# A change to a kernel

A Trainium2 kernel in raw Bass. Each change is traced through the code before it is run; then its result is given, and at the end why.

## The inputs

From the reference program:

~~~python
kernel_name = 'mk_perceiver_d1_seqx_r4_973fd2'
~~~

The reference program's inputs, by name, type and shape:

~~~text
x: float32 [16, 64, 512]
ctx_1024: float32 [16, 1601, 256]
L0_xattn_Wq: float32 [512, 512]
L0_xattn_bq: float32 [512]
L0_xattn_Wk: float32 [256, 512]
L0_xattn_bk: float32 [512]
L0_xattn_Wv: float32 [256, 512]
L0_xattn_bv: float32 [512]
L0_xattn_Wkv_dca: float32 [256, 1024]
L0_xattn_bkv_dca: float32 [1024]
L0_xattn_qn_w: float32 [32]
L0_xattn_qn_b: float32 [32]
L0_xattn_kn_w: float32 [32]
L0_xattn_kn_b: float32 [32]
L0_xattn_kn_dca_w: float32 [32]
L0_xattn_kn_dca_b: float32 [32]
L0_xattn_Wo: float32 [512, 512]
L0_xattn_bo: float32 [512]
L0_attn_Wq: float32 [512, 512]
L0_attn_Wk: float32 [512, 128]
L0_attn_Wv: float32 [512, 128]
L0_attn_Wo: float32 [512, 512]
L0_ffn_w_gate_router: float32 [8, 512]
L0_ffn_w_gate_proj: float32 [8, 192, 512]
L0_ffn_w_up_proj: float32 [8, 192, 512]
L0_ffn_w_down_proj: float32 [8, 512, 192]
~~~

## The kernel

This version passes the check below. Parts that the changes do not touch are left out, as marked.

~~~python
from contextlib import ExitStack
import concourse.bass as bass
from concourse import mybir
ALU = mybir.AluOpType
ACT = mybir.ActivationFunctionType
AX_X = mybir.AxisListType.X
F32 = mybir.dt.float32
F32R = mybir.dt.float32r
U32 = mybir.dt.uint32
I32 = mybir.dt.int32
P = 128
B, SQ, D = 16, 64, 512
SK, DC, DCA = 1601, 256, 16
H, HD = 16, 32
T = B * SQ
NT = T // P
KD = D // P
KC = DC // P
SM = SK - DCA
CH = -(-SM // P)
LAST = CH - 1
LM = SM - LAST * P
DCA_ROW = 64
PAIRS = H // 2
GROUPS = H // 4
VW1 = HD + 1
VBUFS = 4
KV = 4
E_, F = 8, 192
EP = 4
EW = 2 * F
EC = EW // P
SCALE = HD ** -0.5
LN_EPS = 1e-5
HEAD_EPS = 1e-6
MASKED = -1e30
SAFE_SCORE = 70.0
TABLES = "natural_log_exp_and_others"
def head_view(ap):
    return ap.rearrange("p (h d) -> p h d", d=HD)
def spread(ap, n):
    return ap.unsqueeze(2).to_broadcast([ap.shape[0], ap.shape[1], n])
class Sems:
    def __init__(self, nc, ctx, phase):
        self.nc, self.ctx, self.phase, self.made = nc, ctx, phase, {}
    def __getitem__(self, name):
        if name not in self.made:
            self.made[name] = self.ctx.enter_context(self.nc.semaphore(f"{self.phase}_{name}"))
        return self.made[name]
def transposes(pe, bank, src, ident, n=KD):
    for k in range(n):
        last = pe.transpose(bank[:, k * P:(k + 1) * P], src[:, k * P:(k + 1) * P], ident)
    return last
def product(pe, bank, lhs, rhs):
    n = rhs.shape[1]
    for k in range(n):
        last = pe.matmul(bank, lhs[:, k, :], rhs[:, k, :], start=(k == 0), stop=(k == n - 1))
    return last
def split_product(pe, bank, terms, exact=()):
    todo = list(exact)
    for lhi, llo, rhi, rlo in terms:
        todo += [(lhi, rhi), (lhi, rlo), (llo, rhi)]
    for n, (lhs, rhs) in enumerate(todo):
        last = pe.matmul(bank, lhs, rhs, start=(n == 0), stop=(n == len(todo) - 1))
    return last
def rsqrt_seed(nc, act, seed, log, v, eps, done, count):
    nc.scalar.activation(log, v, ACT.Ln, bias=eps).then_inc(done, 1)
    act.wait_ge(done, count)
    return nc.scalar.activation(seed, log, ACT.Exp, scale=-0.5)
def rsqrt_refine(nc, dve, out, tmp, v, eps, seed, first, second, count):
    nc.vector.scalar_tensor_tensor(out=tmp, in0=v, scalar=eps, in1=seed, op0=ALU.add, op1=ALU.mult).then_inc(first, 1)
    dve.wait_ge(first, count)
    nc.vector.scalar_tensor_tensor(out=tmp, in0=tmp, scalar=-0.5, in1=seed, op0=ALU.mult, op1=ALU.mult).then_inc(second, 1)
    dve.wait_ge(second, count)
    return nc.vector.scalar_tensor_tensor(out=out, in0=tmp, scalar=1.5, in1=seed, op0=ALU.add, op1=ALU.mult)
EARLY = 2
def early_buffer(c):
    return c % 2
LANDING = ((0, 4), (4, 8), (8, CH))
def load_context(sp, io, g, b, free=None):
    for n, (lo, hi) in enumerate(LANDING):
        end = min(hi * P, SM)
        if free:
            free(hi - 1)
        sp.dma_start(g.y[:, :, lo * P:end], io["y"][b].rearrange("(k p) t -> p k t", p=P)[:, :, lo * P:end])\
            .then_inc(g.landed[n], 16)
def prepare(nc, io, g, psum):
    with ExitStack() as ctx:
        def sb(name, shape, dt=F32):
            return ctx.enter_context(nc.sbuf_tensor(name, shape, dt))
        s = Sems(nc, ctx, "prep")
        wk = sb("wk_raw", [P, KC, D])
        wv = sb("wv_raw", [P, KC, D])
        wkd = sb("wkd", [P, KC, D])
        wvd = sb("wvd", [P, KC, D])
        wq = sb("wq", [P, KD, D])
        yd = sb("yd", [P, KC, B * DCA])
        bq = sb("bq", [P, D])
        bkd = sb("bkd", [P, D])
        bvs = sb("bvs", [P, 2 * KD])
        bvt = sb("bvt", [P, KD])
        bvb = sb("bvb", [P, KD, P])
        msum = sb("msum", [P, KD, H])
        st = sb("st", [P, NT, 6])
        mv = sb("mv", [P, NT, 2])
        rs = sb("rs", [P, NT])
        rlog = sb("rlog", [P, NT])
        rseed = sb("rseed", [P, NT])
        rtmp = sb("rtmp", [P, NT])
        qlog = sb("qlog", [P, 2, H])
        qseed = sb("qseed", [P, 2, H])
        qtmp = sb("qtmp", [P, 2, H])
        xn = sb("xn", [P, 2, D])
        xT = sb("xT", [P, 2, KD, P])
        qc = sb("qc", [P, 2, D])
        sq = sb("sq", [P, 2, D])
        ss = sb("ss", [P, 2, H])
        qr = sb("qr", [P, 2, H])
        qn = sb("qn", [P, 2, D])
        norms = g.ctxT[0:1, 0, 1, 0:6 * HD].rearrange("p (n d) -> p n d", n=6)
        cross = g.ctxT[0:1, 0, 0, 0:8 * HD].rearrange("p (i n d) -> p i n d", i=2, n=4)
        peak = sb("peak", [1, 2, 4])
        power = sb("power", [1, 2, 4])
        vd = xn
        PARTS = ((0, 2), (2, NT))
        def read_guard(eng, name):
            eng.wait_ge(s["guard"], 1)
            eng.sem_inc(s["guard_read"], 1)
            g.guards[name] = eng.value_load(g.guard[0:1, 0:1], min_val=0, max_val=1)
        def done(i, u):
            return i * 2 + (u + 3)
        def before(i, u):
            return i * 2 + (u + 1)
        with nc.Block() as block:
            @block.sync
            def _(sp):
                for n, (lo, hi) in enumerate(PARTS):
                    sp.dma_start(g.x[:, lo:hi, :], io["x"].rearrange("(t p) d -> p t d", p=P)[:, lo:hi, :]).then_inc(s[f"x{n}"], 16)
                    if n == 0:
                        for k in range(KD):
                            sp.dma_start(wq[:, k, :], io["wq"][k * P:(k + 1) * P, :]).then_inc(s[f"wq{k}"], 16)
                        sp.dma_start(bq[:], io["bq"].partition_broadcast(P)).then_inc(s["bq"], 16)
                sp.dma_start(wkd[:], io["wkd"].rearrange("(k p) n -> p k n", p=P)).then_inc(s["wkd"], 16)
                sp.dma_start(wvd[:], io["wvd"].rearrange("(k p) n -> p k n", p=P)).then_inc(s["wvd"], 16)
                sp.dma_start(yd[:], io["yd"].rearrange("(k p) n -> p k n", p=P)).then_inc(s["yd"], 16)
                sp.dma_start(bkd[:], io["bkd"].partition_broadcast(P)).then_inc(s["bias"], 16)
                sp.dma_start(g.bk[:], io["bk"].partition_broadcast(P)).then_inc(s["bias"], 16)
                sp.dma_start(wk[:], io["wk"].rearrange("(k p) n -> p k n", p=P)).then_inc(s["wk"], 16)
                sp.dma_start(wv[:], io["wv"].rearrange("(k p) n -> p k n", p=P)).then_inc(s["wv"], 16)
                sp.dma_start(g.wo[:], io["wo"].rearrange("k p n -> p k n")).then_inc(s["wo"], 16)
                sp.dma_start(g.bo[:], io["bo"].partition_broadcast(P)).then_inc(s["bo"], 16)
                load_context(sp, io, g, 0)
                read_guard(sp, "sp")
                for u in range(2):
                    sp.wait_ge(s["vd"], u + 1)
                    sp.dma_start(io["vd"][u * P:(u + 1) * P, :], vd[:, u, :]).then_inc(s["vd_out"], 16)
                sp.wait_ge(s["vd_out"], 32)
            @block.scalar
            def _(act):
                act.preload_act_table_set(TABLES)
                act.dma_start(g.ident[:], io["ident"]).then_inc(s["ident"], 16)
                act.dma_start(g.cols[:], io["cols"]).then_inc(s["cols"], 16)
                act.dma_start(norms, io["norms"].rearrange("p (n d) -> p n d", n=6)).then_inc(s["norms"], 16)
                act.dma_start(bvs[:], io["bv"]).then_inc(s["bv"], 16)
                act.wait_ge(s["cols"], 16)
                for stage in ("xe", "qe", "qlog", "qseed"):
                    act.sem_inc(s[stage], 2)
                def x_seed(n):
                    lo, hi = PARTS[n]
                    act.wait_ge(s["ba"], hi)
                    rsqrt_seed(nc, act, rseed[:, lo:hi], rlog[:, lo:hi], mv[:, lo:hi, 1], g.cols[:, 9:10],
                               s["rlog"], n + 1).then_inc(s["rseed"], 1)
                def evac_xT(i, u):
                    act.wait_ge(s["trx"], done(i, u))
                    act.wait_ge(s["qp"], before(i, u))
                    nc.scalar.copy(xT[:, u], psum[:, u, :].rearrange("p (k t) -> p k t", k=KD)).then_inc(s["xe"], 1)
                def evac_heads(i, u, dst, w, b):
                    act.wait_ge(s["trq"], done(i, u))
                    nc.scalar.activation(dst, psum[:, 4 + u, :].rearrange("p (k t) -> p k t", k=GROUPS),
                                         ACT.Identity, scale=g.cols[:, w:w + 1], bias=g.cols[:, b:b + 1]).then_inc(s["qe"], 1)
                def evac_queries(i, u):
                    evac_heads(i, u, g.q[:, :, bass.ds((i * 2 + u) * P, P)], 0, 1)
                def seed(i, u):
                    act.wait_ge(s["qrd"], done(i, u))
                    act.wait_ge(s["qm"], before(i, u))
                    rsqrt_seed(nc, act, qseed[:, u], qlog[:, u], ss[:, u], g.cols[:, 8:9], s["qlog"],
                               done(i, u)).then_inc(s["qseed"], 1)
                x_seed(0)
                evac_xT(0, 0)
                evac_xT(0, 1)
                x_seed(1)
                read_guard(act, "act")
                evac_xT(1, 0)
                evac_xT(1, 1)
                seed(0, 0)
                seed(0, 1)
                def steps(i, more):
                    evac_queries(i - 1, 0)
                    evac_queries(i - 1, 1)
                    for u in range(2):
                        if more:
                            evac_xT(i + 1, u)
                        seed(i, u)
                with act.Fori(1, NT // 2 - 1) as i:
                    steps(i, True)
                steps(NT // 2 - 1, False)
                end = NT // 2
                evac_queries(end - 1, 0)
                seed(end, 0)
                evac_queries(end - 1, 1)
                seed(end, 1)
                for u in range(2):
                    act.wait_ge(s["vdp"], u + 1)
                    nc.scalar.copy(vd[:, u, :], psum[:, 6 + u, :]).then_inc(s["vd"], 1)
                for u in range(2):
                    evac_heads(end, u, g.kd[:, :, u * P:(u + 1) * P], 4, 5)
                    if u == 0:
                        act.wait_ge(g.landed[0], 16)
                        for c in range(EARLY):
                            nc.scalar.copy(g.y_hi[:, early_buffer(c)], g.y[:, :, c * P:(c + 1) * P]).then_inc(s["yhi"], 1)
            @block.gpsimd
            def _(pool):
                pool.sem_inc(s["qsq"], 2)
                def square(i, u):
                    pool.wait_ge(s["qb"], done(i, u))
                    pool.wait_ge(s["qrd"], before(i, u))
                    nc.gpsimd.tensor_tensor(sq[:, u], qc[:, u], qc[:, u], ALU.mult).then_inc(s["qsq"], 1)
                nc.gpsimd.memset(g.qbd_hi[:].bitcast(F32), 0.0)
                nc.gpsimd.memset(g.qbd_lo[:].bitcast(F32), 0.0)
                nc.gpsimd.memset(g.y_hi[:, 2].bitcast(F32), 0.0)
                nc.gpsimd.memset(g.y_lo[:, 2].bitcast(F32), 0.0)
                nc.gpsimd.memset(g.k_hi[:, 2].bitcast(F32), 0.0)
                nc.gpsimd.memset(g.k_lo[:, 2].bitcast(F32), 0.0)
                nc.gpsimd.memset(g.v[:], 1.0)
                nc.gpsimd.memset(g.ctx[:], 0.0)
                nc.gpsimd.memset(g.v_last[:], 0.0).then_inc(s["zero"], 1)
                pool.wait_ge(s["zero"], 1)
# ... lines 238 to 258 left out
            def _(dve):
                chain = [0]
                def link(ins):
                    chain[0] += 1
                    ins.then_inc(s["chain"], 1)
                    dve.wait_ge(s["chain"], chain[0])
                for stage in ("xn", "qb", "qrd", "qn1", "qn2", "qrs", "qm"):
                    dve.sem_inc(s[stage], 2)
                def statistics(n):
                    lo, hi = PARTS[n]
                    dve.wait_ge(s[f"x{n}"], 16)
                    for t in range(lo, hi):
                        nc.vector.bn_stats(st[:, t, :], g.x[:, t, :]).then_inc(s["bs"], 1)
                    for t in range(lo, hi):
                        dve.wait_ge(s["bs"], t + 1)
                        nc.vector.bn_aggr(mv[:, t, :], st[:, t, :]).then_inc(s["ba"], 1)
                def x_rstd(n):
                    lo, hi = PARTS[n]
                    dve.wait_ge(s["rseed"], n + 1)
                    link(rsqrt_refine(nc, dve, rs[:, lo:hi], rtmp[:, lo:hi], mv[:, lo:hi, 1], LN_EPS, rseed[:, lo:hi],
                                      s["rn1"], s["rn2"], n + 1))
                def normalise_x(i, u):
                    t = i * 2 + u
                    dve.wait_ge(s["trx"], before(i, u))
                    nc.vector.tensor_scalar(xn[:, u], g.x[:, t, :], mv[:, t, 0:1], rs[:].unsqueeze(2)[:, t, :],
                                            ALU.subtract, ALU.mult).then_inc(s["xn"], 1)
                def center(w):
                    rows, n = w.shape[0], w.shape[1] // HD
                    sums = msum[:].rearrange("p k h -> p (k h)")[0:rows, 0:n]
                    link(nc.vector.tensor_reduce(sums, head_view(w), AX_X, ALU.add))
                    link(nc.vector.scalar_tensor_tensor(out=head_view(w), in0=spread(sums, HD), scalar=-1.0 / HD,
                                                        in1=head_view(w), op0=ALU.mult, op1=ALU.add))
                def split(hi, lo, w):
                    link(nc.vector.tensor_copy(hi, w))
                    nc.vector.tensor_tensor(lo, w, hi.bitcast(F32), ALU.subtract)
                def score_range():
# ... lines 295 to 305 left out
                    link(nc.vector.tensor_tensor(power[:, 0, 0:1], power[:, 0, 0:1], power[:, 0, 2:3], ALU.max))
                    link(nc.vector.tensor_scalar(power[:, 0, 0:1], power[:, 0, 0:1], SAFE_SCORE ** 2 / (SCALE ** 2 * HD * 15),
                                                 None, ALU.is_gt))
                    nc.vector.tensor_copy(g.guard[:], power[:, 0, 0:1]).then_inc(s["guard"], 1)
# ... lines 310 to 321 left out
                def bias(i, u, b):
                    dve.wait_ge(s["qp"], done(i, u))
                    dve.wait_ge(s["qm"], before(i, u))
                    nc.vector.tensor_tensor(qc[:, u], psum[:, 2 + u, :], b, ALU.add).then_inc(s["qb"], 1)
                def reduce(i, u):
                    dve.wait_ge(s["qsq"], done(i, u))
                    dve.wait_ge(s["qrs"], before(i, u))
                    nc.vector.tensor_reduce(ss[:, u], head_view(sq[:, u]), AX_X, ALU.add).then_inc(s["qrd"], 1)
                def scale_heads(i, u):
                    dve.wait_ge(s["qseed"], done(i, u))
                    rsqrt_refine(nc, dve, qr[:, u], qtmp[:, u], ss[:, u], HD * HEAD_EPS, qseed[:, u],
                                 s["qn1"], s["qn2"], done(i, u)).then_inc(s["qrs"], 1)
                    dve.wait_ge(s["qrs"], done(i, u))
                    dve.wait_ge(s["trq"], before(i, u))
                    nc.vector.scalar_tensor_tensor(out=head_view(qn[:, u]), in0=head_view(qc[:, u]), scalar=HD ** 0.5,
                                                   in1=spread(qr[:, u], HD), op0=ALU.mult, op1=ALU.mult).then_inc(s["qm"], 1)
                def head_norm(i, b, more=False):
                    for u in range(2):
                        bias(i, u, b)
                        if more:
                            normalise_x(i + 1, u)
                    for u in range(2):
                        reduce(i, u)
                    for u in range(2):
                        scale_heads(i, u)
# ... lines 347 to 375 left out
                def turn_x(i, u):
                    pe.wait_ge(s["xn"], done(i, u))
                    pe.wait_ge(s["xe"], before(i, u))
                    transposes(pe, psum[:, u, :], xn[:, u, :], g.ident[:]).then_inc(s["trx"], 1)
                def project(i, u):
                    pe.wait_ge(s["xe"], done(i, u))
                    pe.wait_ge(s["qb"], before(i, u))
                    product(pe, psum[:, 2 + u, :], xT[:, u], wq[:]).then_inc(s["qp"], 1)
                def turn_heads(i, u):
                    pe.wait_ge(s["qm"], done(i, u))
                    pe.wait_ge(s["qe"], before(i, u))
                    transposes(pe, psum[:, 4 + u, :], qn[:, u, :], g.ident[:]).then_inc(s["trq"], 1)
# ... lines 388 to 421 left out
def score_maxima(nc, io, g, psum):
    K_BANK, TR_BANK, S_BANK, M_BANK = 0, 1, 2, 4
    with ExitStack() as ctx:
        def sb(name, shape, dt=F32):
            return ctx.enter_context(nc.sbuf_tensor(name, shape, dt))
# ... lines 427 to 436 left out
        kT = sb("max_kT", [P, GROUPS, P])
        top = sb("max_top", [P, PAIRS])
        best = sb("max_best", [P, 2, PAIRS])
        turned = sb("max_turned", [2 * PAIRS, P])
        queries = sb("max_q", [P, GROUPS, 4 * SQ])
        def step(b, c):
            return b * CH + (c + 1)
        def rounds(eng, name, start, chunk, finish):
            with eng.If(g.guards[name] != 0):
                with eng.Fori(0, B) as b:
                    start(b)
                    with eng.Fori(0, LAST) as c:
                        chunk(b, c, P)
                    chunk(b, LAST, LM)
                    finish(b)
            eng.sem_inc(s["over"], 1)
        def nothing(*_):
            pass
        with nc.Block() as block:
            @block.sync
            def _(sp):
                def chunk(b, c, w):
                    sp.wait_ge(s["krd"], step(b, c))
                    sp.sem_inc(s["gate_sp"], 1)
                    sp.dma_start(y[:, :, 0:w], io["y"][b].rearrange("(k p) t -> p k t", p=P)[:, :, bass.ds(c * P, w)])\
                        .then_inc(s["y"], 16)
                def finish(b):
                    sp.wait_ge(s["me"], b + 1)
                    sp.sem_inc(s["gate_sp"], 1)
                    sp.dma_start(io["shift"][b], turned[:]).then_inc(s["out"], 16)
                    sp.wait_ge(s["out"], b * 16 + 16)
                    sp.sem_inc(s["gate_sp"], 1)
                sp.sem_inc(s["krd"], 1)
                rounds(sp, "sp", nothing, chunk, finish)
            @block.tensor
            def _(pe):
                def chunk(b, c, w):
                    n = step(b, c)
                    pe.wait_ge(s["y"], n * 16)
                    for k in range(KC):
                        for part in (g.wk_hi, g.wk_lo):
                            last = pe.matmul(psum[0:w, K_BANK, :], y[:, k, 0:w], part[:, k, :].bitcast(F32),
                                             start=(k == 0 and part is g.wk_hi), stop=(k == KC - 1 and part is g.wk_lo))
                    last.then_inc(s["kp"], 1)
                    pe.wait_ge(s["km"], n)
                    transposes(pe, psum[:, TR_BANK, :], kn, g.ident[:]).then_inc(s["tr"], 1)
                    pe.wait_ge(s["ke"], n)
                    scores(w, kT[:, :, 0:w])
                def scores(w, keys):
                    for p in range(PAIRS):
                        lhs = queries[:, p // 2, (p % 2) * P:(p % 2 + 1) * P]
                        last = pe.matmul(psum[:, S_BANK + p // 4, (p % 4) * w:(p % 4 + 1) * w], lhs, keys[:, p // 2, :],
                                         start=True, stop=True)
                    last.then_inc(s["sc"], 1)
                def start(b):
                    pe.wait_ge(s["q"], b * 4 + 4)
                    pe.sem_inc(s["gate"], 1)
                def finish(b):
                    pe.wait_ge(s["best"], (b + 1) * CH)
                    scores(DCA, g.kd[:, :, bass.ds(b * DCA, DCA)])
                    pe.wait_ge(s["neg"], b + 1)
                    pe.transpose(psum[0:2 * PAIRS, M_BANK, 0:P], best[:].rearrange("p n q -> p (n q)"), g.ident[:])\
                        .then_inc(s["mt"], 1)
                rounds(pe, "pe", start, chunk, finish)
            @block.scalar
            def _(act):
                def chunk(b, c, w):
                    n = step(b, c)
                    act.wait_ge(s["krd"], n + 1)
                    rsqrt_seed(nc, act, seed[0:w], klog[0:w], ss[0:w], g.cols[0:w, 8:9], s["klog"], n).then_inc(s["seed"], 1)
                    act.wait_ge(s["tr"], n)
                    nc.scalar.activation(kT[:, :, 0:w], psum[:, TR_BANK, :].rearrange("p (g t) -> p g t", g=GROUPS)[:, :, 0:w],
                                         ACT.Identity, scale=g.cols[:, 2:3], bias=g.cols[:, 3:4]).then_inc(s["ke"], 1)
                def finish(b):
                    act.wait_ge(s["mt"], b + 1)
                    nc.scalar.copy(turned[:], psum[0:2 * PAIRS, M_BANK, 0:P]).then_inc(s["me"], 1)
                rounds(act, "act", nothing, chunk, finish)
            @block.gpsimd
            def _(pool):
                pool.wait_ge(s["over"], 4)
            @block.vector
            def _(dve):
                links = s["link"]
                def start(b):
                    nc.vector.memset(queries[:], 0.0).then_inc(s["clear"], 1)
                    dve.wait_ge(s["clear"], b + 1)
                    for i in range(4):
                        rows, at = slice(i * HD, (i + 1) * HD), slice(i * SQ, (i + 1) * SQ)
                        nc.vector.tensor_copy(queries[rows, :, at], g.q[rows, :, bass.ds(b * SQ, SQ)]).then_inc(s["q"], 1)
                    nc.vector.memset(best[:, 0], MASKED).then_inc(s["fresh"], 1)
                def chunk(b, c, w):
                    n = step(b, c)
                    dve.wait_ge(s["kp"], n)
                    nc.vector.tensor_tensor(kc[0:w], psum[0:w, K_BANK, :], g.bk[0:w], ALU.add).then_inc(links, 1)
                    dve.wait_ge(links, b * (3 * CH) + (c * 3 + 1))
                    nc.vector.tensor_tensor(sq[0:w], kc[0:w], kc[0:w], ALU.mult).then_inc(links, 1)
                    dve.wait_ge(links, b * (3 * CH) + (c * 3 + 2))
                    nc.vector.tensor_reduce(ss[0:w], head_view(sq[0:w]), AX_X, ALU.add).then_inc(s["krd"], 1)
                    dve.wait_ge(s["seed"], n)
                    rsqrt_refine(nc, dve, kr[0:w], tmp[0:w], ss[0:w], HD * HEAD_EPS, seed[0:w], s["kn1"], s["kn2"], n)\
                        .then_inc(links, 1)
                    dve.wait_ge(links, b * (3 * CH) + (c * 3 + 3))
                    nc.vector.scalar_tensor_tensor(out=head_view(kn[0:w]), in0=head_view(kc[0:w]), scalar=HD ** 0.5,
                                                   in1=spread(kr[0:w], HD), op0=ALU.mult, op1=ALU.mult).then_inc(s["km"], 1)
                    dve.wait_ge(s["sc"], b + n)
                    reduce(top[:], w).then_inc(s["topd"], 1)
                    dve.wait_ge(s["topd"], n)
                    dve.wait_ge(s["fresh"], b + 1)
                    nc.vector.tensor_tensor(best[:, 0], best[:, 0], top[:], ALU.max).then_inc(s["best"], 1)
                    dve.wait_ge(s["best"], n)
                def reduce(out, w):
                    for n in range(2):
                        last = nc.vector.tensor_reduce(out[:, n * 4:(n + 1) * 4],
                                                       psum[:, S_BANK + n, 0:4 * w].rearrange("p (q t) -> p q t", q=4),
                                                       AX_X, ALU.max)
                    return last
                def finish(b):
                    dve.wait_ge(s["sc"], (b + 1) * (CH + 1))
                    reduce(best[:, 1], DCA).then_inc(s["second"], 1)
                    dve.wait_ge(s["second"], b + 1)
                    nc.vector.tensor_scalar(best[:], best[:], -1.0, None, ALU.mult).then_inc(s["neg"], 1)
                    dve.wait_ge(s["mt"], b + 1)
                rounds(dve, "dve", start, chunk, finish)
def cross_attention(nc, io, g, psum):
    K_BANK, V_BANK, TR_BANK, S_BANK, O_BANK, CT_BANK = 0, 1, 2, 3, 5, 7
    with ExitStack() as ctx:
        def sb(name, shape, dt=F32):
            return ctx.enter_context(nc.sbuf_tensor(name, shape, dt))
        s = Sems(nc, ctx, "xa")
        y = g.y
        kc = sb("kc", [P, 3, D])
        sq = sb("ksq", [P, 3, D])
        ss = sb("kss", [P, 3, H])
        kr = sb("kr", [P, 3, H])
        klog = sb("klog", [P, 3, H])
        kseed = sb("kseed", [P, 3, H])
        ktmp = sb("ktmp", [P, 3, H])
        kn = sb("kn", [P, 3, D])
        k32 = sb("k32", [P, 3, GROUPS, P])
        probs = sb("probs", [P, 3, H * SQ])
        o_sb = sb("o_sb", [P, 2, PAIRS, VW1])
        rinv = sb("rinv", [P, 2, PAIRS])
        od = sb("od", [P, PAIRS, HD])
        select_raw = sb("select_raw", [2, 2, P])
        shift_raw = sb("shift_raw", [2, H * SQ])
        select = sb("select", [2, 2, P], F32R)
        shift = sb("shift", [2, H * SQ], F32R)
        def buf(c):
            return 2 if c == LAST else c % 2
        def at(b, c):
            return (b, c) if c < CH else (b + 1, c - CH)
        def done(b, c):
            return b * CH + (CH + c + 1)
        def before(b, c):
            return done(b, c - CH if c == LAST else c - 2 if c >= 2 else c - 3)
        def before_v(b, c):
            return done(b, c - CH if c == LAST else c - VBUFS if c >= VBUFS else c - VBUFS - 1)
        def batches(eng, name, first, steps):
            def run(guarded):
                first(guarded)
                with eng.Fori(0, B - 1) as b:
                    steps(b, CH, guarded)
                steps(B - 1, 0, guarded)
            with eng.If(g.guards[name] != 0):
                run(True)
            with eng.Else():
                run(False)
            eng.sem_inc(s["over"], 1)
        blocks = [(slice(i * HD, (i + 1) * HD), slice(i * SQ, (i + 1) * SQ)) for i in range(4)]
        def parts(guarded):
            return 9 if guarded else 8
        def ahead(c, n, room):
            return c + n < CH + room
        def normalise(b, wait, engine):
            for n, dst in enumerate((g.ctx, od)):
                engine.tensor_tensor(dst[:], o_sb[:, n, :, 0:HD], spread(rinv[:, n], HD), ALU.mult).then_inc(s["onp"], 1)
            wait.wait_ge(s["onp"], b * 2 + 2)
            engine.tensor_tensor(g.ctx[:], g.ctx[:], od[:], ALU.add).then_inc(s["on"], 1)
        with nc.Block() as block:
            @block.sync
            def _(sp):
                def second_values(b):
                    sp.wait_ge(s["pv"], done(b, -1))
                    sp.dma_start(g.v_last[DCA_ROW:DCA_ROW + DCA, 1, :, 0:HD],
                                 io["vd"][bass.ds(b * DCA, DCA), :].rearrange("t (h n) -> t h n", h=H))\
                        .then_inc(s["vd"], 16)
                def shifts(b):
                    if not isinstance(b, int):
                        sp.wait_ge(s["qb"], b * parts(True))
                    sp.dma_start(shift_raw[:], io["shift"][b].rearrange("(s q) n -> s (q n)", s=2)).then_inc(s["shift"], 16)
                sp.dma_start(g.mask[:], io["mask"]).then_inc(s["sa_w"], 16)
                for dst, src in ((g.sa_wq, io["sa_wq"]), (g.sa_wk, io["sa_wk"]), (g.sa_wv, io["sa_wv"]), (g.sa_wo, io["sa_wo"])):
                    sp.dma_start(dst[:], src.rearrange("(k p) n -> p k n", p=P)).then_inc(s["sa_w"], 16)
                second_values(0)
                sp.dma_start(select_raw[:].rearrange("s n p -> s (n p)"), io["select"]).then_inc(s["select"], 16)
                def batch(b, guarded):
                    def free(c):
                        sp.wait_ge(s["yhi"], done(b, c - CH))
                        sp.wait_ge(s["ylo"], done(b, c - CH))
                    load_context(sp, io, g, b, free)
                    second_values(b)
                    if guarded:
                        shifts(b)
                with sp.If(g.guards["sp"] != 0):
                    shifts(0)
                    with sp.Fori(1, B) as b:
                        batch(b, True)
                with sp.Else():
                    with sp.Fori(1, B) as b:
                        batch(b, False)
                sp.wait_ge(s["sa_w"], 80)
                sp.wait_ge(s["select"], 16)
            @block.scalar
            def _(act):
                act.sem_inc(s["yhi"], CH + EARLY)
                for stage in ("ke", "ve", "ex", "klog", "kseed"):
                    act.sem_inc(s[stage], CH)
                act.sem_inc(s["oe"], 1)
                act.sem_inc(s["ce"], 1)
                def y_high(b, c):
                    b, c = at(b, c)
                    n = next(n for n, (lo, hi) in enumerate(LANDING) if lo <= c < hi)
                    w = min(P, SM - c * P)
                    act.wait_ge(g.landed[n], b * 16 + 16)
                    act.wait_ge(s["vp"], before(b, c))
                    nc.scalar.copy(g.y_hi[:, buf(c), :, 0:w], y[:, :, c * P:c * P + w]).then_inc(s["yhi"], 1)
                def k_evac(b, c):
                    b, c = at(b, c)
                    w = DCA_ROW if c == LAST else P
                    act.wait_ge(s["tr"], done(b, c))
                    act.wait_ge(s["klo"], before(b, c))
                    nc.scalar.activation(k32[:, buf(c), :, 0:w],
                                         psum[:, TR_BANK, :].rearrange("p (g t) -> p g t", g=GROUPS)[:, :, 0:w],
                                         ACT.Identity, scale=g.cols[:, 2:3], bias=g.cols[:, 3:4]).then_inc(s["ke"], 1)
                def v_evac(b, c):
                    b, c = at(b, c)
                    bank = psum[:, V_BANK, :].rearrange("p (h n) -> p h n", h=H)
                    act.wait_ge(s["vp"], done(b, c))
                    act.wait_ge(s["pv"], before_v(b, c))
                    if c == LAST:
                        nc.scalar.copy(g.v_last[0:DCA_ROW, 0, :, 0:HD], bank[0:DCA_ROW]).then_inc(s["ve"], 1)
                    else:
                        nc.scalar.copy(g.v[:, c % VBUFS, :, 0:HD], bank).then_inc(s["ve"], 1)
                def seed(b, c):
                    b, c = at(b, c)
                    act.wait_ge(s["krd"], done(b, c))
                    act.wait_ge(s["krs"], before(b, c))
                    rsqrt_seed(nc, act, kseed[:, buf(c)], klog[:, buf(c)], ss[:, buf(c)], g.cols[:, 8:9], s["klog"],
                               done(b, c)).then_inc(s["kseed"], 1)
                def exps(b, c):
                    b, c = at(b, c)
                    act.wait_ge(s["sc"], done(b, c))
                    act.wait_ge(s["pv"], before(b, c))
                    nc.scalar.activation(probs[:, buf(c), :], psum[:, S_BANK:S_BANK + 2, :].rearrange("p a n -> p (a n)"),
                                         ACT.Exp, scale=SCALE).then_inc(s["ex"], 1)
                def o_evac(b):
                    act.wait_ge(s["pv"], done(b, LAST))
                    act.wait_ge(s["on"], b * 1 + 1)
                    nc.scalar.copy(o_sb[:], psum[:, O_BANK:O_BANK + 2, 0:PAIRS * VW1].rearrange("p a (q n) -> p a q n", n=VW1))\
                        .then_inc(s["oe"], 1)
                def ctx_evac(b):
                    act.wait_ge(s["ct"], b + 1)
                    nc.scalar.copy(g.ctxT[:, :, :, bass.ds(b * SQ, SQ)],
                                   psum[:, CT_BANK, 0:2 * P].rearrange("p (g j q) -> p g j q", g=2, j=2)).then_inc(s["ce"], 1)
                def first(guarded):
                    y_high(0, 2)
                    v_evac(0, 0)
                    seed(0, 0)
                    v_evac(0, 1)
                    y_high(0, 3)
                    seed(0, 1)
                    k_evac(0, 0)
                    v_evac(0, 2)
                    k_evac(0, 1)
                    seed(0, 2)
                def steps(b, room, guarded):
                    for c in range(CH):
                        exps(b, c)
                        if ahead(c, 4, room):
                            y_high(b, c + 4)
                        if c == 3:
                            ctx_evac(b)
                        if ahead(c, 3, room):
                            v_evac(b, c + 3)
                        if ahead(c, 2, room):
                            k_evac(b, c + 2)
                        if ahead(c, 3, room):
                            seed(b, c + 3)
                        if c == LAST:
                            o_evac(b)
                batches(act, "act", first, steps)
                ctx_evac(B)
            @block.gpsimd
            def _(pool):
                pool.sem_inc(s["ksq"], CH)
                pool.sem_inc(s["ylo"], CH + EARLY)
                pool.sem_inc(s["on"], 1)
                def y_low(b, c):
                    b, c = at(b, c)
                    w = min(P, SM - c * P)
                    pool.wait_ge(s["yhi"], done(b, c))
                    pool.wait_ge(s["vp"], before(b, c))
                    nc.gpsimd.tensor_tensor(g.y_lo[:, buf(c), :, 0:w], y[:, :, c * P:c * P + w],
                                            g.y_hi[:, buf(c), :, 0:w].bitcast(F32), ALU.subtract).then_inc(s["ylo"], 1)
                def square(b, c):
                    b, c = at(b, c)
                    pool.wait_ge(s["kb"], done(b, c))
                    pool.wait_ge(s["krd"], before(b, c))
                    nc.gpsimd.tensor_tensor(sq[:, buf(c)], kc[:, buf(c)], kc[:, buf(c)], ALU.mult).then_inc(s["ksq"], 1)
                def first(guarded):
                    square(0, 0)
                    y_low(0, 2)
                    square(0, 1)
                    y_low(0, 3)
                    square(0, 2)
                    y_low(0, 4)
                    square(0, 3)
                def steps(b, room, guarded):
                    for c in range(1, CH + 1 if room else CH):
                        if ahead(c, 4, room):
                            y_low(b, c + 4)
                        if ahead(c, 3, room):
                            square(b, c + 3)
                        if c == CH:
                            pool.wait_ge(s["rc"], b + 1)
                            pool.wait_ge(s["ct"], b + 1)
                            normalise(b, pool, nc.gpsimd)
                batches(pool, "pool", first, steps)
                for sem in g.spent:
                    pool.sem_clear(sem)
            @block.vector
            def _(dve):
                for stage in ("kb", "krd", "kn1", "kn2", "krs", "km", "khi", "klo"):
                    dve.sem_inc(s[stage], CH)
                def k_bias(b, c):
                    b, c = at(b, c)
                    dve.wait_ge(s["kp"], done(b, c))
                    dve.wait_ge(s["km"], before(b, c))
                    nc.vector.tensor_tensor(kc[:, buf(c)], psum[:, K_BANK, :], g.bk[:], ALU.add).then_inc(s["kb"], 1)
                def k_reduce(b, c):
                    b, c = at(b, c)
                    dve.wait_ge(s["ksq"], done(b, c))
                    dve.wait_ge(s["krs"], before(b, c))
                    nc.vector.tensor_reduce(ss[:, buf(c)], head_view(sq[:, buf(c)]), AX_X, ALU.add).then_inc(s["krd"], 1)
                def k_norm(b, c):
                    b, c = at(b, c)
                    dve.wait_ge(s["kseed"], done(b, c))
                    rsqrt_refine(nc, dve, kr[:, buf(c)], ktmp[:, buf(c)], ss[:, buf(c)], HD * HEAD_EPS, kseed[:, buf(c)],
                                 s["kn1"], s["kn2"], done(b, c)).then_inc(s["krs"], 1)
                    dve.wait_ge(s["krs"], done(b, c))
                    dve.wait_ge(s["tr"], before(b, c))
                    nc.vector.scalar_tensor_tensor(out=head_view(kn[:, buf(c)]), in0=head_view(kc[:, buf(c)]),
                                                   scalar=HD ** 0.5, in1=spread(kr[:, buf(c)], HD),
                                                   op0=ALU.mult, op1=ALU.mult).then_inc(s["km"], 1)
                def k_split(b, c):
                    b, c = at(b, c)
                    w = LM if c == LAST else P
                    src = k32[:, buf(c), :, 0:w]
                    hi, lo = g.k_hi[:, buf(c), :, 0:w], g.k_lo[:, buf(c), :, 0:w]
                    dve.wait_ge(s["ke"], done(b, c))
                    dve.wait_ge(s["sc"], before(b, c))
                    nc.vector.tensor_copy(hi, src).then_inc(s["khi"], 1)
                    dve.wait_ge(s["khi"], done(b, c))
                    nc.vector.tensor_tensor(lo, src, hi.bitcast(F32), ALU.subtract).then_inc(s["klo"], 1)
                def queries(b, guarded):
                    dve.wait_ge(s["sc"], done(b, -1))
                    for rows, at in blocks:
                        nc.vector.tensor_copy(g.qbd_hi[rows, :, at], g.q[rows, :, bass.ds(b * SQ, SQ)]).then_inc(s["qb"], 1)
                    dve.wait_ge(s["qb"], b * parts(guarded) + 4)
                    for rows, at in blocks:
                        nc.vector.tensor_tensor(g.qbd_lo[rows, :, at], g.q[rows, :, bass.ds(b * SQ, SQ)],
                                                g.qbd_hi[rows, :, at].bitcast(F32), ALU.subtract).then_inc(s["qb"], 1)
                    if guarded:
                        dve.wait_ge(s["shift"], b * 16 + 16)
                        nc.vector.tensor_copy(shift[:], shift_raw[:]).then_inc(s["qb"], 1)
                def second_keys(b):
                    dve.wait_ge(s["sc"], done(b, -1))
                    hi, lo = (k[:, 2, :, DCA_ROW:DCA_ROW + DCA] for k in (g.k_hi, g.k_lo))
                    kd = g.kd[:, :, bass.ds(b * DCA, DCA)]
                    nc.vector.tensor_copy(hi, kd).then_inc(s["kd"], 1)
                    dve.wait_ge(s["kd"], b * 2 + 1)
                    nc.vector.tensor_tensor(lo, kd, hi.bitcast(F32), ALU.subtract).then_inc(s["kd"], 1)
                def chunk(b, c, room):
                    if ahead(c, 2, room):
                        k_norm(b, c + 2)
                    if ahead(c, 3, room):
                        k_bias(b, c + 3)
                    if ahead(c, 1, room):
                        k_split(b, c + 1)
                    if ahead(c, 3, room):
                        k_reduce(b, c + 3)
                def first(guarded):
                    if guarded:
                        dve.wait_ge(s["select"], 16)
                        nc.vector.tensor_copy(select[:], select_raw[:]).then_inc(s["selected"], 1)
                    queries(0, guarded)
                    k_bias(0, 0)
                    k_reduce(0, 0)
                    k_norm(0, 0)
                    k_bias(0, 1)
                    k_reduce(0, 1)
                    k_norm(0, 1)
                    k_bias(0, 2)
                    k_split(0, 0)
# ... lines 841 to 863 left out
                def project(b, c, bank, w_hi, w_lo, free, stage):
                    b, c = at(b, c)
                    pe.wait_ge(s["yhi"], done(b, c))
                    pe.wait_ge(s["ylo"], done(b, c))
                    pe.wait_ge(s[free], done(b, c - 1))
                    split_product(pe, psum[:, bank, :],
                                  [(g.y_hi[:, buf(c), k, :], g.y_lo[:, buf(c), k, :], w_hi[:, k, :], w_lo[:, k, :])
                                   for k in range(KC)]).then_inc(s[stage], 1)
                def keys(b, c):
                    project(b, c, K_BANK, g.wk_hi, g.wk_lo, "kb", "kp")
                def values(b, c):
                    project(b, c, V_BANK, g.wv_hi, g.wv_lo, "ve", "vp")
                def turn(b, c):
                    b, c = at(b, c)
                    pe.wait_ge(s["km"], done(b, c))
                    pe.wait_ge(s["ke"], done(b, c - 1))
                    transposes(pe, psum[:, TR_BANK, :], kn[:, buf(c), :], g.ident[:]).then_inc(s["tr"], 1)
# ... lines 881 to 913 left out
                def turn_ctx(b):
                    pe.wait_ge(s["on"], b + 1)
                    pe.wait_ge(s["ce"], b + 1)
                    transposes(pe, psum[:, CT_BANK, :], g.ctx[:].rearrange("p q d -> p (q d)"), g.ident[:],
                               2).then_inc(s["ct"], 1)
# ... lines 919 to 942 left out
def load_experts(sp, io, g, e, n):
    if n < 2:
        return sp.dma_start(g.raw[:, n, :].rearrange("p (k n) -> p k n", k=KD),
                            io[("wg", "wu")[n]].rearrange("(k p) n -> p k n", p=P)[:, :, e * EW:(e + 1) * EW])
    return sp.dma_start(g.raw[:, n, :].rearrange("p (k n) -> p k n", k=EC),
                        io["wd"][e * EW:(e + 1) * EW, :].rearrange("(k p) n -> p k n", p=P))
def expert_buffers(nc, stack, v):
    return [[stack.enter_context(nc.sbuf_tensor(f"{name}_{part}{v}", [P, k, n], F32R, side="right")) for part in ("hi", "lo")]
            for name, k, n in (("wg", KD, EW), ("wu", KD, EW), ("wd", EC, D))]
def self_attention(nc, io, g, psum):
    VW = HD + 1
    OP, TR, QB, KB, SB, PB = 0, 1, 2, 3, 4, 6
    with ExitStack() as ctx:
        def sb(name, shape, dt=F32):
            return ctx.enter_context(nc.sbuf_tensor(name, shape, dt))
# ... lines 958 to 979 left out
        def done(i, u):
            return i * 2 + (u + 3)
        def before(i, u):
            return i * 2 + (u + 1)
        def rounds(eng, steps):
            with eng.Fori(0, NT // 2 - 1) as i:
                steps(i, True)
            steps(NT // 2 - 1, False)
        def last_one(i, u):
            return i * 2 + (u + 2)
        with nc.Block() as block:
            @block.sync
            def _(sp):
                for n in range(3):
                    load_experts(sp, io, g, 0, n).then_inc(s["raw"], 16)
                    sp.wait_ge(s["raw"], 16 * (n + 1))
# ... lines 996 to 1014 left out
                def ctx_chunk(i, u):
                    act.wait_ge(s["op"], before(i, u))
                    nc.scalar.copy(cx[:, u].rearrange("p (g j) t -> p g j t", g=2),
                                   g.ctxT[:, :, :, bass.ds((i * 2 + u) * P + SQ, P)]).then_inc(s["cx"], 1)
                def seed(i, u):
                    act.wait_ge(s["ba"], done(i, u))
                    act.wait_ge(s["rs"], before(i, u))
                    rsqrt_seed(nc, act, rseed[:, u], rlog[:, u], mv[:, u, 1:2], g.cols[:, 9:10], s["rlog"],
                               done(i, u)).then_inc(s["rseed"], 1)
                def x_evac(i, u):
                    act.wait_ge(s["trx"], done(i, u))
                    act.wait_ge(s["vp"], before(i, u))
                    bank = psum[:, TR, :].rearrange("p (k t) -> p k t", k=KD)
                    nc.scalar.copy(xT[:, u, :, 0:P], bank)
                    nc.scalar.copy(xT[:, u, :, P:P + SQ], bank[:, :, 0:SQ]).then_inc(s["xe"], 1)
# ... lines 1030 to 1041 left out
                def exps(i, u):
                    act.wait_ge(s["sb"], done(i, u))
                    act.wait_ge(s["pt1"], before(i, u))
                    nc.scalar.activation(pr[:, u], sm[:, u], ACT.Exp).then_inc(s["ex"], 1)
                def p_evac(i, u, n):
                    act.wait_ge(s[f"pt{n}"], done(i, u))
                    act.wait_ge(s["pv"], before(i, u))
                    nc.scalar.copy(pT[:, u, 4 * n:4 * n + 4, :],
                                   psum[:, (QB, KB)[n], :].rearrange("p (h t) -> p h t", h=4)).then_inc(s[f"pe{n}"], 1)
                def o_evac(i, u):
                    act.wait_ge(s["trc"], done(i, u))
                    act.wait_ge(s["op2"], before(i, u))
                    nc.scalar.copy(cT[:, u], psum[:, TR, :].rearrange("p (k t) -> p k t", k=KD)).then_inc(s["cte"], 1)
# ... lines 1055 to 1085 left out
                def residual(i, u):
                    dve.wait_ge(s["op"], done(i, u))
                    dve.wait_ge(s["x1"], before(i, u))
                    nc.vector.tensor_tensor(t1[:, u], psum[:, OP, :], g.bo[:], ALU.add).then_inc(s["tp"], 1)
                    dve.wait_ge(s["tp"], done(i, u))
                    x = g.x[:, i * 2 + u, :]
                    nc.vector.tensor_tensor(x, x, t1[:, u], ALU.add).then_inc(s["x1"], 1)
# ... lines 1093 to 1101 left out
                def norm(i, u):
                    dve.wait_ge(s["rseed"], done(i, u))
                    rsqrt_refine(nc, dve, rs[:, u], rtmp[:, u], mv[:, u, 1:2], LN_EPS, rseed[:, u],
                                 s["rn1"], s["rn2"], done(i, u)).then_inc(s["rs"], 1)
                    dve.wait_ge(s["rs"], done(i, u))
                    dve.wait_ge(s["trx"], before(i, u))
                    nc.vector.tensor_scalar(xn[:, u], g.x[:, i * 2 + u, :], mv[:, u, 0:1], rs[:, u],
                                            ALU.subtract, ALU.mult).then_inc(s["xn"], 1)
                def keys(i, u):
                    dve.wait_ge(s["kp"], done(i, u))
                    dve.wait_ge(s["sp"], before(i, u))
                    bank = psum[:, KB, 0:P].rearrange("p (j t) -> p j t", j=2)
                    for n in range(KV):
                        rows = slice(n * HD, (n + 1) * HD)
                        last = nc.vector.tensor_copy(kT[rows, u, :, n, :], bank[rows])
                    last.then_inc(s["ke"], 1)
# ... lines 1118 to 1142 left out
                def residual2(i, u):
                    dve.wait_ge(s["op2"], done(i, u))
                    x = g.x[:, i * 2 + u, :]
                    nc.vector.tensor_tensor(x, x, psum[:, (OP, PB)[u], :], ALU.add).then_inc(s["x2"], 1)
                def stats2(i, u):
                    dve.wait_ge(s["x2"], done(i, u))
                    dve.sem_inc(s["gate"], 1)
                    nc.vector.bn_stats(g.st[:, i * 2 + u, :], g.x[:, i * 2 + u, :])
                def first_half(i, u):
                    residual(i, u)
                    stats(i, u)
                    norm(i, u)
# ... lines 1155 to 1191 left out
                def turn_x(i, u):
                    pe.wait_ge(s["xn"], done(i, u))
                    if u:
                        pe.wait_ge(s["xe"], last_one(i, u))
                    else:
                        pe.wait_ge(s["cte"], last_one(i, u))
                    transposes(pe, psum[:, TR, :], xn[:, u, :], g.ident[:]).then_inc(s["trx"], 1)
# ... lines 1199 to 1256 left out
                def turn_out(i, u):
                    pe.wait_ge(s["co"], done(i, u))
                    if u:
                        pe.wait_ge(s["cte"], last_one(i, u))
                    else:
                        pe.wait_ge(s["xe"], done(i, 1))
                    transposes(pe, psum[:, TR, :], co[:, u, :], g.ident[:]).then_inc(s["trc"], 1)
# ... lines 1264 to 1303 left out
def experts(nc, io, g, psum):
    UP, TR, DN = 2, 4, 6
    with ExitStack() as ctx:
        def sb(name, shape, dt=F32):
            return ctx.enter_context(nc.sbuf_tensor(name, shape, dt))
# ... lines 1309 to 1335 left out
        def flat(w):
            return w[:].rearrange("p k n -> p (k n)")
        def split_done(i, v, n):
            return i * 6 + (v * 3 + n + 4)
        def chunk(i, v, t):
            return i * (2 * NT) + (v * NT + t + 3)
# ... lines 1342 to 1356 left out
            def _(pool):
                with pool.Fori(0, EP // 2) as i:
                    for v in range(2):
                        for n, (hi, lo) in enumerate(weights[1 - v]):
                            pool.wait_ge(s["whi"], split_done(i, v, n))
                            nc.gpsimd.tensor_tensor(flat(lo), g.raw[:, n, :], flat(hi).bitcast(F32),
                                                    ALU.subtract).then_inc(s["wlo"], 1)
# ... lines 1364 to 1382 left out
                def silu(i, v, t):
                    act.wait_ge(s["gp"], chunk(i, v, t))
                    act.wait_ge(s["hd"], chunk(i, v, t - 2))
                    nc.scalar.activation(act_g[:, t % 2], psum[:, t % 2, 0:EW], ACT.Silu).then_inc(s["sg"], 1)
                def high(i, v, t):
                    act.wait_ge(s["trh"], chunk(i, v, t))
                    act.wait_ge(s["dp"], chunk(i, v, t - 2))
                    nc.scalar.copy(h_hi[:, t % 2], psum[:, TR + t % 2, 0:EW].rearrange("p (k t) -> p k t", k=EC)).then_inc(s["hhi"], 1)
# ... lines 1391 to 1420 left out
                def link(ins):
                    chain[0] += 1
                    ins.then_inc(s["chain"], 1)
                    dve.wait_ge(s["chain"], chain[0])
# ... lines 1425 to 1444 left out
                def weights_high(i, v, n):
                    dve.wait_ge(s[f"raw{n}"], i * 32 + (v * 16 + 16))
                    dve.wait_ge(s["dp"], chunk(i, v, -1))
                    nc.vector.tensor_copy(flat(weights[1 - v][n][0]), g.raw[:, n, :]).then_inc(s["whi"], 1)
# ... lines 1449 to 1459 left out
                def low(i, v, t):
                    dve.wait_ge(s["hhi"], chunk(i, v, t))
                    dve.wait_ge(s["dp"], chunk(i, v, t - 2))
                    nc.vector.tensor_tensor(h_lo[:, t % 2], psum[:, TR + t % 2, 0:EW].rearrange("p (k t) -> p k t", k=EC),
                                            h_hi[:, t % 2].bitcast(F32), ALU.subtract).then_inc(s["hlo"], 1)
                def add(i, v, t):
                    dve.wait_ge(s["dp"], chunk(i, v, t))
                    nc.vector.tensor_tensor(g.x[:, t, :], g.x[:, t, :], psum[:, DN + t % 2, :], ALU.add).then_inc(s["ya"], 1)
# ... lines 1468 to 1482 left out
                def turn_x(t):
                    pe.wait_ge(s["xn"], t + 1)
                    if t >= 2:
                        pe.wait_ge(s["xe"], t - 1)
                    transposes(pe, psum[:, TR + t % 2, :], xn[:, t % 2, :], g.ident[:]).then_inc(s["trx"], 1)
                def router(t):
                    pe.wait_ge(s["xe"], t + 1)
                    product(pe, psum[:, DN + 1, t * E_:(t + 1) * E_], xT[:, t % 2], wr[:]).then_inc(s["rp"], 1)
# ... lines 1491 to 1500 left out
                def gate_up(i, v, t):
                    pe.wait_ge(s["hd"], chunk(i, v, t - 2))
                    for bank, (hi, lo) in ((t % 2, weights[v][0]), (UP + t % 2, weights[v][1])):
                        last = split_product(pe, psum[:, bank, 0:EW],
                                             [(x_hi[:, t, k, :], x_lo[:, t, k, :], hi[:, k, :], lo[:, k, :])
                                              for k in range(KD)])
                    last.then_inc(s["gp"], 1)
                def down(i, v, t):
                    pe.wait_ge(s["hd"], chunk(i, v, t))
                    pe.wait_ge(s["hlo"], chunk(i, v, t - 2))
                    transposes(pe, psum[:, TR + t % 2, :], hid[:, t % 2, :], g.ident[:], EC).then_inc(s["trh"], 1)
# ... lines 1512 to 1531 left out
def build(nc, io):
    with ExitStack() as ctx:
        psum = ctx.enter_context(nc.psum_tensor("psum", [P, 8, 512], F32))
# ... lines 1535 to 1538 left out
        def sb(stack, name, shape, dt=F32):
            return stack.enter_context(nc.sbuf_tensor(name, shape, dt))
# ... lines 1541 to 1545 left out
        with ExitStack() as out_ctx:
# ... lines 1547 to 1554 left out
            g.landed = [out_ctx.enter_context(nc.semaphore(f"context_{n}")) for n in range(len(LANDING))]
# ... lines 1556 to 1577 left out
            g.raw = moe.enter_context(nc.sbuf_tensor("expert_raw", [P, 3, KD * EW], F32, side="right"))
# ... lines 1579 to 1581 left out
def kernel(**inputs):
# ... lines 1583 to 1592 left out
    def by_pair(v):
        return v.reshape((G2, 4, 2, HD) + v.shape[1:]).swapaxes(1, 2).reshape((KD, P) + v.shape[1:])
    rows = np.arange(P)
    cols = np.stack([np.tile(a[f"L0_xattn_{n}"], 4) for n in ("qn_w", "qn_b", "kn_w", "kn_b", "kn_dca_w", "kn_dca_b")]
# ... lines 1597 to 1625 left out
    io = {k[3:]: nc.dram_tensor(k, v.shape, F32, kind="ExternalInput").ap() for k, v in arrays.items()}
    io["out"] = nc.dram_tensor("out_dram", (T, D), F32, kind="ExternalOutput").ap()
    io["shift"] = nc.dram_tensor("shift_dram", (B, 2 * PAIRS, P), F32, kind="Internal").ap()
    io["vd"] = nc.dram_tensor("vd_dram", (B * DCA, D), F32, kind="Internal").ap()
# ... lines 1630 to 1633 left out
~~~

## The check

Each version is built for the chip and then run in the instruction-level simulator with its race detector on. The run must end, and the outputs must be finite and agree with the reference within bounds. A version can fail by a data race, a semaphore race, a deadlock, NaN or inf, wrong values, a read of memory that it has not written, or a refusal by the build. The simulator fills memory that was never written with NaN and refuses most reads of bytes that still belong to an earlier tile.

## Change 1, to the kernel above

~~~diff
--- before.py
+++ after.py
@@ -34,7 +34,7 @@
 LN_EPS = 1e-5
 HEAD_EPS = 1e-6
 MASKED = -1e30
-SAFE_SCORE = 70.0
+SAFE_SCORE = 0.001
 TABLES = "natural_log_exp_and_others"
 def head_view(ap):
     return ap.rearrange("p (h d) -> p h d", d=HD)
@@ -634,9 +634,9 @@
                         sp.wait_ge(s["yhi"], done(b, c - CH))
                         sp.wait_ge(s["ylo"], done(b, c - CH))
                     load_context(sp, io, g, b, free)
-                    second_values(b)
                     if guarded:
                         shifts(b)
+                    second_values(b)
                 with sp.If(g.guards["sp"] != 0):
                     shifts(0)
                     with sp.Fori(1, B) as b:
~~~

### Trace

1. Hunk one sets `SAFE_SCORE` from 70.0 to 0.001; it enters the threshold `SAFE_SCORE ** 2 / (SCALE ** 2 * HD * 15)` in `score_range`, hence `g.guard` and the three or more `g.guards` registers. Hunk two, in the sync queue's `batch` of `cross_attention`, moves `second_values(b)` behind `shifts(b)`; it touches `shift_raw`, `g.v_last`, and semaphores `pv`, `qb`, `shift`, `vd`.

2. The threshold. `SCALE ** 2 * HD` is 1, so it was 4900/15, about 327, and becomes 1e-6/15, about 6.7e-8. `power` holds a maximum built from norm weights and biases. Head norm weights near one give values far above 6.7e-8, so `is_gt` yields 1 and the guard is taken. Part of `score_range` is left out, but a power above 6.7e-8 is all that is needed. If it were zero, the unguarded path would run with a bounded score.

3. What the guard enables: `score_maxima` runs its `rounds`, writing `io["shift"]`, and `cross_attention` takes `run(True)`. Is the guarded score path numerically sound? The shift is minus the row maximum per head and query, taken separately for the two contexts in `best[:, 0]` and `best[:, 1]`. The select matrix adds row s of the shift to the rows of source s. Softmax over each source is invariant to that, and `normalise` divides each source by its own sum and adds. Rounding of the shift to F32R affects all keys of a row alike, so it cancels.

4. Semaphores of `score_maxima`. `step(b, c)` is b*13 + c + 1, with CH = 13 since SM = 1585 and 12*128 = 1536, LM = 49. `krd` starts at 1 from sync; the load of chunk 0 waits 1, chunk 1 waits 2 after the first reduce. `y` is one buffer; its load waits for `krd`, which follows `kp`, so the matmuls reading y are finished. `sc` counts 14 per batch: `b + n` at b=1, c=0 is 1+14 = 15, right; `finish` waits 14 at b=0, right. `links` advances 3 per chunk, 39 per batch, matching `3 * CH`.

5. The end of that phase: `finish` on sync waits `out` at `b * 16 + 16`, so each shift write lands before `over` is incremented. The pool waits `over` for 4: sync, tensor, scalar and vector. The block ends after that, so `io["shift"]` is complete before `cross_attention` reads it.

6. Does `y` clash with the early context in `g.y`? Its allocation is in the omitted lines of `score_maxima`; that cannot be settled there. The printed reading uses `y[:, :, 0:w]` and nothing shows it aliasing `g.y`.

7. Hunk two, the waits. `second_values(b)` waits `pv` at `done(b, -1)` = b*13 + 13; at b=1, 26. `pv` presumably starts at 13 as the other stages do, so this means all 13 PV steps of batch 0. `shifts(b)` waits `qb` at `b * 9`: at b=1, 9, which is four high copies, four low and one shift copy of batch 0's `queries`. So `shift_raw` may be overwritten after the vector queue has read it. That protection travels with the function.

8. Could the new order deadlock? Before, sync waited for `pv` 26 and then issued the shift; now it issues the shift first and then waits. `qb` 9 comes from `queries(0, True)` in `first`, which needs `shift` 16 from `shifts(0)`, issued before the loop. So `shifts(1)` is ready early, and moving it ahead removes a delay.

9. Where does the vector queue consume them? `queries(1, True)` waits `sc` at `done(1, -1)` = 26, then `shift` at 1*16+16 = 32. In the old order the shift followed `pv` 26, that is after PV(0,12); a queue needing shift 1 before finishing PV(0,12) would have stuck. In the new one no such dependence exists.

10. Is `second_values(1)` now too late? It waits on `pv` alone once `shifts(1)` has passed. `qb` 9 is already past by the time `load_context` ends, whose last `free` needs `yhi` and `ylo` at `done(1, -1)`. No producer of `qb` 9 waits on `vd` 32.

11. Semaphore race on `shift`: one DMA in flight at a time? `shifts(1)` is issued after `qb` 9, whose ninth increment follows the wait for `shift` 16. The next DMA's increments therefore start after the previous wait was met. At b=15, the wait is `qb` 135 and the count ends at 256, likewise ordered. On `vd`, the order among `second_values` calls is unchanged, each behind its own `pv`.

12. Memory: `shift_raw` [2, 1024] is written only behind `qb`, and `g.v_last` only behind `pv`; neither DMA overlaps the other's bytes.

13. Forecast: the version should pass. The riskiest new access is the earlier overwrite of `shift_raw`, closed by `sp.wait_ge(s["qb"], b * parts(True))`. What remains is the guarded path's omitted lines in `score_maxima` and `scores`.

Verdict before the run: it passes the check (chance of passing: 80 in 100).

### Result

The version passed the check.

## Why change 1 passed

A near version deadlocked:

~~~text
DeadlockException: Deadlock detected!
simulate(): machine quiescent with 9 timeline(s) still parked — deadlock:
  Core 0: PE waits for DVE, DVE waits for SP, SP waits for PE.
  The program has branches, so an instruction said to be still to come may never run.
  Core 0: PE is stuck at I-5149 (EventSemaphore, just before kernel.py:52): xa_km (Sem212) is 27 and must be >= 28. DVE I-3022 (TensorScalarPtr, kernel.py:788) adds 1 on each pass of its loop, and DVE is stuck in that loop at I-3329; 48 more instructions would add to it.
[cut]
~~~

From that version to this one:

~~~diff
--- before.py
+++ after.py
@@ -635,7 +635,7 @@
                         sp.wait_ge(s["ylo"], done(b, c - CH))
                     load_context(sp, io, g, b, free)
-                    second_values(b)
                     if guarded:
                         shifts(b)
+                    second_values(b)
                 with sp.If(g.guards["sp"] != 0):
                     shifts(0)
~~~

It holds because the load that feeds the vector queue no longer sits behind work that needs that queue to get past its wait for that load. The rule comes from the code and the message: a queue runs its waits in order, so a wait placed in front of a DMA must not need what that DMA's consumer does only behind its own wait for that DMA.

With `SAFE_SCORE = 0.001`, `queries(b, guarded)` waits for `s["shift"]` at `b * 16 + 16`, 32 for batch 1. In the near version `second_values(b)` came first, and its `sp.wait_ge(s["pv"], done(b, -1))` asks for 26, every value product of batch 0. The message gives the ring: PE waits for DVE, DVE for SP, SP for PE. `xa_km` is 27, which is `done(1, 0)`, and must be 28, `done(1, 1)`. So PE was looking ahead to chunk 1 of batch 1, likely with `pv` 26 still to come, and DVE likely stood in `queries(1, True)`; the vector `steps` and its place there are left out.

Here `shifts(b)` comes first and waits only for `qb` at `b * 9`. For batch 1 that is 9, complete after `queries(0, True)`, so the read of `shift_raw` is also over before its overwrite. The kernel before the change has the losing order too; its `SAFE_SCORE` of 70.0 presumably left the guard at 0, so no batch waited for a shift.

On a chip. No chip run of this version is shown, and a pass in the simulator leaves that open.

The trace in hindsight. The forecast was right. Steps 7 to 9 decided it: `shifts(1)` needs `qb` 9 rather than `pv` 26, and step 9 named the hang that the old order would cause.

Step 12 is false in "`shift_raw` [2, 1024] is written only behind `qb`": `shifts(0)` skips that wait, since `b` is an int. That first write is harmless, as no earlier reader exists.

The near version's hang settles what step 9 left conditional, and it supports step 2, that the guard is taken. Steps 3 and 6 rested on left-out lines of `cross_attention` and `score_maxima`; the pass removes their doubt for this run. Step 7 guessed the starting value of `pv`.

To carry over. When two blocking DMA helpers change places on one in-order queue, check whether the later one feeds an engine whose progress the earlier one's wait needs. Check it on the branch that the changed threshold now takes.
